# A change to a kernel

A Trainium2 kernel in raw Bass. Each change is traced through the code before it is run; then its result is given, and at the end why.

## The inputs

From the reference program:

~~~python
kernel_name = 'mk_prb_d2_jaxref_r4_9a1ab1'
~~~

The reference program's inputs, by name, type and shape:

~~~text
L0_attn_x: float32 [4, 1024, 256]
L0_attn_Wq: float32 [256, 256]
L0_attn_Wk: float32 [256, 256]
L0_attn_Wv: float32 [256, 256]
L0_ffn_Wr: float32 [256, 8]
L0_ffn_br: float32 [8]
L0_ffn_W1: float32 [8, 256, 1024]
L0_ffn_b1: float32 [8, 1024]
L0_ffn_W2: float32 [8, 1024, 256]
L0_ffn_b2: float32 [8, 256]
L1_attn_W_qkv: float32 [256, 768]
L1_attn_W_out: float32 [256, 256]
L1_ffn_W_r: float32 [256, 256]
L1_ffn_W_k: float32 [256, 256]
L1_ffn_W_v: float32 [256, 256]
L1_ffn_mu_r: float32 [256]
L1_ffn_mu_k: float32 [256]
~~~

## The kernel

This version passes the check below. Parts that the changes do not touch are left out, as marked.

~~~python
from contextlib import ExitStack
import concourse.bass as bass
from concourse import mybir
F32 = mybir.dt.float32
F32R = mybir.dt.float32r
F16 = mybir.dt.float16
BF16 = mybir.dt.bfloat16
I32 = mybir.dt.int32
U32 = mybir.dt.uint32
ALU = mybir.AluOpType
ACT = mybir.ActivationFunctionType
X = mybir.AxisListType.X
ds = bass.ds
P = 128
# ... lines 15 to 21 left out
        self.B, self.T, self.D = x.shape
        self.E, _, self.H = W1.shape
        self.N = self.B * self.T
        self.DC = self.D // P
        self.HC = self.H // P
        self.BT = self.T // P
# ... lines 28 to 42 left out
def constants(nc, s):
    ctx = s.ctx
    def sb(name, shape, dt=F32):
        return ctx.enter_context(nc.sbuf_tensor(name, shape, dt))
# ... lines 47 to 59 left out
    s.shared = sb("shared", [P, 2, 8 * s.D])
# ... lines 61 to 70 left out
    s.attending = [ctx.enter_context(nc.semaphore(n)) for n in (
        "score_mm", "max_done", "prob_ready", "prob_turned", "pT_hi", "pT_lo", "pv_mm", "inv_done", "attended")]
    s.ps = ctx.enter_context(nc.psum_tensor("ps", [P, 8, 512], F32))
# ... lines 74 to 76 left out
def rows_of(a):
    first = 0
# ... lines 79 to 95 left out
def load_weights(sp, s, W1, W2, e, raw, loaded):
    n = s.DC * s.H
    sp.dma_start(raw[:, 0:n].rearrange("p (c h) -> p c h", c=s.DC),
                 W1.rearrange("e (c p) h -> e p c h", p=P)[e]).then_inc(loaded[0], 16)
    sp.dma_start(raw[:, n:].rearrange("p (k d) -> p k d", k=s.HC),
                 W2.rearrange("e (k p) d -> e p k d", p=P)[e]).then_inc(loaded[1], 16)
def norm_route_attend(nc, s, x, Wq, Wk, Wv, Wr, br, b1, W1, W2, xn_rows):
    B, BT, NT, D, DC, E, K, T, MT = s.B, s.BT, s.NT, s.D, s.DC, s.E, s.K, s.T, s.MT
    ps = s.ps
    with ExitStack() as ctx:
        def sb(name, shape, dt=F32):
            return ctx.enter_context(nc.sbuf_tensor(name, shape, dt))
        def sem(name):
            return ctx.enter_context(nc.semaphore(name))
# ... lines 110 to 112 left out
        xh, xl = sb("xh", [P, 2, DC, T], F32R), sb("xl", [P, 2, DC, T], F32R)
# ... lines 114 to 119 left out
        row_sum, row_inv, neg_max = sb("row_sum", [P, BT]), sb("row_inv", [P, BT]), sb("neg_max", [P, BT])
# ... lines 121 to 158 left out
        x_loaded = [sem(f"x_loaded{n}") for n in range(len(UNITS))]
        w_loaded, small_loaded = sem("w_loaded"), sem("small_loaded")
        const_ready, numbers_ready = sem("const_ready"), sem("numbers_ready")
        block_found, row_found, tokens_scaled, table_mm, table_added, tabled = (sem(n) for n in (
            "block_found", "row_found", "tokens_scaled", "table_mm", "table_added", "tabled"))
        padded = sem("padded")
        wh_ready, wl_ready = sem("wh_ready"), sem("wl_ready")
        w_turned, wqkT_ready, folded, ah_ready, al_ready = (sem(n) for n in (
            "w_turned", "wqkT_ready", "folded", "ah_ready", "al_ready"))
        b1_ready = sem("b1_ready")
        stats_done, mv_done, std_done, rstd_done, shift_done, xn_ready = (sem(n) for n in (
            "stats_done", "mv_done", "std_done", "rstd_done", "shift_done", "xn_ready"))
        xn_stored = [sem(f"xn_stored{u}") for u in range(2)]
        turned, xnT_ready, lgT_mm, lgT_ready, lg_turned, lg_ready = (sem(n) for n in (
            "turned", "xnT_ready", "lgT_mm", "lgT_ready", "lg_turned", "lg_ready"))
        step = sem("step")
        centered, exp_done, picked, counted, routed = (sem(n) for n in (
            "centered", "exp_done", "picked", "counted", "routed"))
        xh_ready, xl_ready, proj_mm, proj_hi, proj_lo = s.projecting
        score_mm, max_done, prob_ready, prob_turned, pT_hi, pT_lo, pv_mm, inv_done, attended = s.attending
# ... lines 179 to 187 left out
        NS = len(STEPS)
        NZ = DC * (T // 512)
        NPROJ = NZ + BT // 2
# ... lines 191 to 203 left out
        def _(sp):
            xv = x.rearrange("b (i p) d -> b p i d", p=P)
            for n, (b, tiles) in enumerate(UNITS):
                sp.dma_start(s.x_acc[:, tiles[0] * D:(tiles[-1] + 1) * D].rearrange("p (i d) -> p i d", d=D),
                             xv[b][:, tiles[0] - b * BT:tiles[-1] + 1 - b * BT]).then_inc(x_loaded[n], 16)
                if n == 1:
                    sp.wait_ge(padded, 2)
                    sp.dma_start(wr[:, :, 0:E], Wr.rearrange("(c p) e -> p c e", p=P)).then_inc(small_loaded, 16)
# ... lines 212 to 214 left out
                    sp.dma_start(b1r[:, :], b1.rearrange("e (c p) -> (e c) p", p=P)).then_inc(small_loaded, 16)
                if n == 2:
                    for m, w in enumerate((Wq, Wk, Wv)):
                        sp.dma_start(w3[:, m], w.rearrange("(c p) e -> p c e", p=P)).then_inc(w_loaded, 16)
            for b in range(B):
                sp.wait_ge(xn_ready, b + 2)
                sp.dma_start(xn_rows.rearrange("(b i p) d -> b p i d", b=B, p=P)[b], xn(b)
                             ).then_inc(xn_stored[(0, 1, 1, 0)[b]], 16)
            for u in range(2):
                sp.wait_ge(xn_stored[u], 16 * (B // 2))
            sp.wait_ge(routed, 1)
# ... lines 226 to 263 left out
        def _(pe):
# ... lines 265 to 352 left out
            def attend(b, first, last):
# ... lines 354 to 386 left out
                def values(a):
# ... lines 388 to 390 left out
                    pe.wait_ge(attended, NS * b + a + 1)
# ... lines 392 to 400 left out
                for a in range(NS):
# ... lines 402 to 404 left out
                    if a == 0:
                        pe.wait_ge(attended, NS * b + 2)
# ... lines 407 to 422 left out
        def _(act):
# ... lines 424 to 436 left out
            def turned_out(b):
                for q in range(4):
                    act.wait_ge(turned, 4 * b + q + 1)
                    at = slice(q // 2 * 512, (q // 2 + 1) * 512)
                    act.activation(xnT(b, q % 2, at), ps[:, q, :], ACT.Copy).then_inc(xnT_ready, 1)
# ... lines 442 to 455 left out
            act.activation(s.b1T[:, :], ps[:, 7, 0:E * s.HC], ACT.Copy).then_inc(b1_ready, 1)
# ... lines 457 to 463 left out
            act.activation(wh[:, :, :], w3[:, 2], ACT.Copy).then_inc(wh_ready, 1)
# ... lines 465 to 469 left out
            act.activation(xh[:, 0], xnT_early[:, :, 0:T], ACT.Copy).then_inc(xh_ready, 1)
# ... lines 471 to 495 left out
            def attend(b, first, last):
# ... lines 497 to 503 left out
                def turned_hi(a):
                    act.wait_ge(prob_turned, NS * b + a + 1)
                    act.wait_ge(attended, NS * b + a + 1)
                    n = blocks_of(a)
                    act.activation(pTh[:, a % 2, 0:n, :].rearrange("p j q -> p (j q)"),
                                   ps[:, 4:6, :].rearrange("p h k -> p (h k)")[:, 0:n * P], ACT.Copy).then_inc(pT_hi, 1)
# ... lines 510 to 535 left out
        def _(dve):
            V = nc.vector
            dve.sem_inc(attended, 2)
# ... lines 539 to 583 left out
            V.scalar_tensor_tensor(al[:, :, :], ps[:, 7, :].rearrange("p (c d) -> p c d", c=DC), D ** -0.5,
                                   ah[:, :, :].bitcast(F32), ALU.mult, ALU.subtract).then_inc(al_ready, 1)
# ... lines 586 to 594 left out
            def project_lo(b, results):
                for n in results:
# ... lines 597 to 601 left out
                    else:
                        at = (slice(None), slice(2 * (n - NZ), 2 * (n - NZ) + 2), slice(None))
                        V.tensor_tensor(vl[at], ps[:, bank_of(n), :].rearrange("p (j d) -> p j d", j=2),
                                        vh[at].bitcast(F32), ALU.subtract).then_inc(proj_lo, 1)
# ... lines 606 to 611 left out
            V.tensor_tensor(R[0], lg, per_tile(col[:, 0, :]), ALU.subtract).then_inc(centered, 1)
# ... lines 613 to 741 left out
            def attend(b, first, last):
# ... lines 743 to 747 left out
                def turned_lo(a):
                    dve.wait_ge(pT_hi, NS * b + a + 1)
                    n = blocks_of(a)
                    V.tensor_tensor(pTl[:, a % 2, 0:n, :].rearrange("p j q -> p (j q)"),
                                    ps[:, 4:6, :].rearrange("p h k -> p (h k)")[:, 0:n * P],
                                    pTh[:, a % 2, 0:n, :].rearrange("p j q -> p (j q)").bitcast(F32),
                                    ALU.subtract).then_inc(pT_lo, 1)
                def add_attention(a):
# ... lines 756 to 765 left out
                    op.then_inc(attended, 1)
# ... lines 767 to 885 left out
def experts(nc, s, W1, W2, b1, b2, W_qkv, W_r, W_k, W_v, xn_rows, expert_out):
    D, DC, E, H, HC, MT = s.D, s.DC, s.E, s.H, s.HC, s.MT
    NQ = HC // 2
    ps = s.ps
    with ExitStack() as ctx:
        def sb(name, shape, dt=F32):
            return ctx.enter_context(nc.sbuf_tensor(name, shape, dt))
        def sem(name):
            return ctx.enter_context(nc.semaphore(name))
# ... lines 895 to 905 left out
        passed = sem("passed")
        b2_loaded = [sem(f"b2_loaded{u}") for u in range(4)]
        b1_loaded, rows_up, biased = sem("b1_loaded"), sem("rows_up"), sem("biased")
        w1_loaded = [s.raw_loaded[0], sem("w1_loaded_odd")]
        w2_loaded = [s.raw_loaded[1], sem("w2_loaded_odd")]
        y_stored = [sem(f"y_stored{u}") for u in range(2)]
        w1_hi, w1_lo, w2_hi, w2_lo = sem("w1_hi"), sem("w1_lo"), sem("w2_hi"), sem("w2_lo")
        rows_turned, xT_hi, xT_lo = sem("rows_turned"), sem("xT_hi"), sem("xT_lo")
        up_mm, relu_done, h_hi, h_lo, down_mm, y_done = (sem(n) for n in (
# ... lines 915 to 930 left out
        def _(sp):
            def load(tile):
                e = tile.expert(sp)
                if not tile.is_first():
                    if tile.lead is None:
                        sp.wait_ge(w1_lo, NQ * (tile.j - 1))
                        sp.wait_ge(w2_lo, NQ * (tile.j - 1))
# ... lines 938 to 942 left out
                if tile.lead is None:
                    sp.wait_ge(y_done, tile.j - (1 if tile.kind == 0 else 2))
                sp.dma_start(b2row[:, tile.b2_slot, :], b2[ds(e, 1), :].rearrange("e d -> (e d)").partition_broadcast(P)
                             ).then_inc(b2_loaded[tile.b2_slot], 16)
                if tile.lead == 1:
                    sp.dma_start(s.wqkv, W_qkv.rearrange("(c p) e -> p c e", p=P)).then_inc(s.later_loaded, 16)
                if tile.is_last():
                    sp.wait_ge(biased, 2 * s.COUNTS[2])
# ... lines 951 to 953 left out
            def store(tile):
                sp.wait_ge(y_done, tile.j + 1)
# ... lines 956 to 966 left out
            for u in range(2):
                sp.wait_ge(y_stored[u], 16 * (MT // 2))
# ... lines 969 to 1066 left out
        def _(act):
            def split(tile, q):
# ... lines 1069 to 1072 left out
                act.activation(w1h[:, u, :, cols], w1raw[u][:, :, cols], ACT.Copy).then_inc(w1_hi, 1)
            def turned_hi(tile):
                act.wait_ge(rows_turned, tile.j + 1)
                act.activation(xTh[:, :, 0:tile.size], turned_rows(tile), ACT.Copy).then_inc(xT_hi, 1)
            first = ExpertTile(s, None, 0)
# ... lines 1078 to 1089 left out
            def body(tile):
# ... lines 1091 to 1094 left out
                for w in range(tile.units):
# ... lines 1096 to 1105 left out
                    act.activation(hh[:, slot, 0:tile.width], h32[:, at, 0:tile.width], ACT.Copy).then_inc(h_hi, 1)
# ... lines 1107 to 1123 left out
        def _(dve):
            V = nc.vector
            def split1(tile, q):
                dve.wait_ge(w1_hi, NQ * tile.j + q + 1)
                cols = slice(q * H // NQ, (q + 1) * H // NQ)
                u = tile.parity
                V.tensor_tensor(w1l[:, u, :, cols], w1raw[u][:, :, cols], w1h[:, u, :, cols].bitcast(F32),
                                ALU.subtract).then_inc(w1_lo, 1)
            def split2(tile, q):
                ks = slice(2 * q, 2 * q + 2)
# ... lines 1134 to 1138 left out
                V.tensor_tensor(w2l[:, u, ks], w2raw[u][:, ks], w2h[:, u, ks].bitcast(F32), ALU.subtract
                                ).then_inc(w2_lo, 1)
            def turned_lo(tile):
                dve.wait_ge(xT_hi, tile.j + 1)
                at = (slice(None), slice(None), slice(0, tile.size))
                V.tensor_tensor(xTl[at], turned_rows(tile), xTh[at].bitcast(F32), ALU.subtract).then_inc(xT_lo, 1)
            first = ExpertTile(s, None, 0)
            split1(first, 0)
            turned_lo(first)
            for q in range(1, NQ):
                split1(first, q)
# ... lines 1150 to 1167 left out
            def one_block(tile):
# ... lines 1169 to 1174 left out
                for half in range(2):
                    dve.wait_ge(h_hi, tile.unit + half + 1)
                    V.scalar_tensor_tensor(hl[:, half, :], ps[:, 2 + half, :], 0.0, hh[:, half, :].bitcast(F32),
                                           ALU.max, ALU.subtract).then_inc(h_lo, 1)
# ... lines 1179 to 1183 left out
            def body(tile):
# ... lines 1185 to 1189 left out
                for w in range(tile.units):
                    slot = w % 4
                    dve.wait_ge(h_hi, tile.unit + w + 1)
                    at = slice(0, tile.width)
                    V.tensor_tensor(hl[:, slot, at], h32[:, slot % 2, at], hh[:, slot, at].bitcast(F32), ALU.subtract
# ... lines 1195 to 1199 left out
                    if later is None:
                        if w in (1, 2):
                            dve.wait_ge(kh_ready, 2 * s.B - 3 + w)
                            V.tensor_tensor(kl[:, :, key_half(w - 1)], s.xnT_last[:, :, key_half(w - 1)],
                                            kh[:, :, key_half(w - 1)].bitcast(F32), ALU.subtract).then_inc(kl_ready, 1)
# ... lines 1205 to 1221 left out
            expert_tiles(dve, s, body)
def combine_and_layer1(nc, s, expert_out, W_out, mu_r, mu_k, rope_cos, rope_sin, out):
    B, BT, D, DC, T, K = s.B, s.BT, s.D, s.DC, s.T, s.K
    HD = rope_cos.shape[1]
    HP = P // HD
    NG = BT // 2
    LOADS = 1 + 2 * DC + 2
    HB = T // 2
    ps = s.ps
    with ExitStack() as ctx:
        def sb(name, shape, dt=F32):
            return ctx.enter_context(nc.sbuf_tensor(name, shape, dt))
        def sem(name):
            return ctx.enter_context(nc.semaphore(name))
# ... lines 1236 to 1239 left out
        xnT = sb("xnT1", [P, DC, T + 1])
        qk = sb("qk", [P, 2, 2, 2 * D])
        with ExitStack() as attention_only:
            def parts(name, shape):
                return [attention_only.enter_context(nc.sbuf_tensor(name + half, shape, F32R)) for half in "hl"]
            zh, zl = parts("z_last_", [P, DC, T])
            vh, vl = parts("v_last_", [P, BT, D])
            pTh, pTl = parts("pT_last_", [P, 2, BT, P])
        kh, kl = s.last_keys
# ... lines 1249 to 1258 stand in the diff
        qT = xkT
# ... lines 1260 to 1266 stand in the diff
        wT = sb("wT", [P, 3, DC, D])
        mu, rest_of_mu = sb("mu", [P, 2, DC]), sb("rest_of_mu", [P, 2, DC])
        cos, sin = sb("cos", [P, BT, HD]), sb("sin", [P, BT, HD])
        den = sb("den", [P, 2, 2, DC, HP])
        loaded, const_ready, weights_turned, weights_ready, passed = (sem(n) for n in (
            "loaded", "const_ready1", "weights_turned", "weights_ready", "passed1"))
        first_added, combined = sem("first_added"), sem("combined")
        stats_done, mv_done, std_done, rstd_done, shift_done, xn_ready = (sem(n) for n in (
            "stats_done1", "mv_done1", "std_done1", "rstd_done1", "shift_done1", "xn_ready1"))
        turned, xnT_ready, mu_ready = sem("turned1"), sem("xnT_ready1"), sem("mu_ready")
        k_scaled, r_scaled, k_mixed, r_mixed = sem("k_scaled"), sem("r_scaled"), sem("k_mixed"), sem("r_mixed")
        qkv_mm, qkv_out, rotated, straight_done, summed, clipped, exp_done, feat_done = (sem(n) for n in (
            "qkv_mm", "qkv_out", "rotated", "straight_done", "summed", "clipped", "exp_done1", "feat_done"))
# ... lines 1280 to 1285 stand in the diff
        out_mm, out_added, final, stored = (sem(n) for n in ("out_mm", "out_added", "final", "stored"))
        gate_added, last_final, copied = sem("gate_added"), sem("last_final"), sem("copied")
        _, kl_ready, proj_mm, proj_hi, proj_lo = s.projecting
        score_mm, max_done, prob_ready, prob_turned, pT_hi, pT_lo, pv_mm, inv_done, attended = s.attending
# ... lines 1290 to 1300 left out
        def turns(b, u):
            i, size, count = units(b)[u]
            return [(c, 2 * u + c, slice(0, size * P), slice(i * P, (i + size) * P), 2 * (count - 1) + c + 1)
# ... lines 1304 to 1306 left out
        LAST = B - 1
        NS = len(STEPS)
        NZ = DC * (T // 512)
        NPROJ = NZ + BT // 2
        PROJECTED, ATTENDED = NPROJ * LAST, NS * LAST
# ... lines 1312 to 1318 left out
            return z[:, n // 2, n % 2 * 512:(n % 2 + 1) * 512]
        def v_pair(v, n):
            return v[:, 2 * (n - NZ):2 * (n - NZ) + 2, :]
        block = ctx.enter_context(nc.Block())
        @block.sync
        def _(sp):
            sp.dma_start(wout[:, :, :], W_out.rearrange("(c p) e -> p c e", p=P)).then_inc(loaded, 16)
            for n, m in enumerate((mu_r, mu_k)):
                for c in range(DC):
                    sp.dma_start(mu[:, n, c:c + 1], m[c * P:(c + 1) * P].rearrange("(p a) -> p a", a=1)
                                 ).then_inc(loaded, 16)
            sp.dma_start(cos[:, :, :], rope_cos.rearrange("(i p) f -> p i f", p=P)).then_inc(loaded, 16)
            sp.dma_start(sin[:, :, :], rope_sin.rearrange("(i p) f -> p i f", p=P)).then_inc(loaded, 16)
            rows_out = out.rearrange("b (i p) d -> b p i d", p=P)
            for b in range(B - 1):
                sp.wait_ge(final, NG * b + NG)
                sp.dma_start(rows_out[b], x_tile(b * BT, BT).rearrange("p (i d) -> p i d", d=D)).then_inc(stored, 16)
            b = B - 1
            for n in range(NG):
                sp.wait_ge(last_final, n + 1)
                sp.dma_start(rows_out[b][:, 2 * n:2 * n + 2], x_tile(b * BT + 2 * n, 2).rearrange(
                    "p (i d) -> p i d", d=D)).then_inc(stored, 16)
            sp.wait_ge(stored, 16 * (B - 1 + NG))
        @block.gpsimd
        def _(pool):
            def gather_beside(b):
                beside = [(qkv_mm, NG * b + n + 1) for n in range(NG)]
                beside += [(k_mm, 4 * b + 1), (k_mm, 4 * b + 3), (r_mm, NG * b + 1), (r_mm, NG * b + 3)]
                for start, size, count in units(b):
                    pool.wait_ge(combined, count)
                    for i in range(start, start + size):
                        product, count = beside[i]
                        pool.wait_ge(product, count)
# ... lines 1352 to 1367 left out
            pool.affine_select(out=heads, in_=heads, compare_op=ALU.is_ge, fill=0.0, base=0,
                               pattern=[[-HD, HP], [0, HD]], channel_multiplier=1).then_inc(const_ready, 1)
            pool.wait_ge(const_ready, 4)
            pool.affine_select(out=heads, in_=heads, compare_op=ALU.is_gt, fill=0.0, base=HD,
                               pattern=[[HD, HP], [0, HD]], channel_multiplier=-1).then_inc(const_ready, 1)
# ... lines 1373 to 1375 left out
            beside_last += [(score_mm, ATTENDED + 1), (score_mm, ATTENDED + 2), (score_mm, ATTENDED + 3),
                            (pv_mm, ATTENDED + 1)]
            for i in range(1, BT):
                product, count = beside_last[i - 1]
                pool.wait_ge(product, count)
# ... lines 1381 to 1393 left out
            pool.wait_ge(loaded, 16 * LOADS)
# ... lines 1395 to 1399 left out
        def _(pe):
# ... lines 1401 to 1415 left out
            def product(dst, lhsT, rhs):
                pe.matmul(dst, lhsT(0), rhs(0), start=True, stop=False)
                return pe.matmul(dst, lhsT(1), rhs(1), start=False, stop=True)
            def product_of_parts(dst, ah, al, bh, bl):
                for c in range(DC):
                    pe.matmul(dst, ah(c), bh(c), start=(c == 0), stop=False)
                    pe.matmul(dst, ah(c), bl(c), start=False, stop=False)
                    mm = pe.matmul(dst, al(c), bh(c), start=False, stop=(c == DC - 1))
                return mm
            def tile_of(i):
                return slice(i * P, (i + 1) * P)
            def half_of(h):
                return slice(h * HB, (h + 1) * HB)
# ... lines 1429 to 1432 left out
            def project(results):
                for n in results:
# ... lines 1435 to 1437 left out
                    if n < NZ:
                        m, half = n // 2, n % 2
                        pe.wait_ge(kl_ready, LAST + half + 1)
                        at = slice(half * 512, (half + 1) * 512)
                        for c in range(DC):
                            mm = three(bank, ah[:, c, tile_of(m)], al[:, c, tile_of(m)], kh[:, c, at], kl[:, c, at],
# ... lines 1444 to 1465 left out
            def turn_rows(a):
                pe.wait_ge(prob_ready, ATTENDED + a + 1)
                if a == 0:
                    pe.wait_ge(weights_ready, 1)
                if a > 0:
                    pe.wait_ge(pT_lo, ATTENDED + a)
# ... lines 1472 to 1477 left out
            def values(a):
                pe.wait_ge(pT_lo, ATTENDED + a + 1)
                if a == 0:
                    pe.wait_ge(proj_lo, PROJECTED + NPROJ)
                pe.wait_ge(attended, ATTENDED + a + 1)
# ... lines 1483 to 1488 left out
            def attend_last():
                project(range(NPROJ - 1))
                scores(0)
                for a in range(NS):
# ... lines 1493 to 1497 left out
                    if a == 0:
                        pe.wait_ge(attended, ATTENDED + 2)
# ... lines 1500 to 1505 left out
            def body(b, first, last):
                pe.wait_ge(out_added, NG * b + NG - 1)
                for n in range(NG):
                    if first and n < 2:
                        pe.wait_ge(attended, ATTENDED + NS + 1 + n)
# ... lines 1511 to 1516 left out
                    for j in range(2):
                        i = 2 * n + j
                        ah, al = (lambda c: xh[:, c, tile_of(i)]), (lambda c: xl[:, c, tile_of(i)])
                        product_of_parts(ps[:, (4 + 3 * n + j) % 8, :], ah, al,
                                         lambda c: wqkvh[:, c, 0:2 * D], lambda c: wqkvl[:, c, 0:2 * D])
                        mm = product_of_parts(ps[:, (6 + 3 * n) % 8, j * D:(j + 1) * D], ah, al,
# ... lines 1523 to 1526 left out
                for n in range(4):
# ... lines 1528 to 1530 left out
                    product(ps[:, n, :], lambda c: wT[:, 1, c, tile_of(m)], lambda c: xkT[:, c, half_of(h)]
# ... lines 1532 to 1534 left out
                for n in range(NG):
                    for j in range(2):
                        mm = product(ps[:, 4 + n, j * D:(j + 1) * D], lambda c: xrT[:, c, tile_of(2 * n + j)],
                                     lambda c: wT[:, 0, c, :])
                    mm.then_inc(r_mm, 1)
                for n in range(4):
# ... lines 1541 to 1544 left out
                    for i in range(4):
                        mm = pe.transpose(ps[:, n, tile_of(i)], feat[:, 4 * h + i, tile_of(c)], s.ident[:, :])
                    mm.then_inc(qT_mm, 1)
                pe.wait_ge(gate_ready, NG * b + 2)
                for c in range(DC):
                    for i in range(BT):
                        for q in range(NQ):
                            of = slice(D + c * P + q * Q, D + c * P + (q + 1) * Q)
# ... lines 1553 to 1555 left out
                def mix_values(pairs):
                    for n in pairs:
                        if n == 2:
                            pe.wait_ge(qT_ready, 4 * b + 2)
                        for j in range(2):
                            mm = product(ps[:, (6 + n) % 8, j * D:(j + 1) * D],
                                         lambda c: act_k[:, c, tile_of(2 * n + j)], lambda c: wT[:, 2, c, :])
                        mm.then_inc(v_mm, 1)
                def quotients(pairs):
                    for n in pairs:
                        if n >= 2:
                            pe.wait_ge(gated, NG * b + 2 * (n - 1))
                        for i in (2 * n, 2 * n + 1):
                            for c in range(DC):
                                mm = pe.matmul(ps[:, (2 + i) % 8, c * (P + HP):(c + 1) * (P + HP)],
                                               qT[:, c, tile_of(i)], kv[:, c, :], start=True, stop=True)
                        mm.then_inc(nd_mm, 1)
# ... lines 1573 to 1589 stand in the diff
                mix_values(range(3))
                pe.wait_ge(qT_ready, 4 * b + 4)
                pe.wait_ge(kv_ready, b + 1)
                quotients([0, 1])
# ... lines 1594 to 1605 left out
            pe.wait_ge(loaded, 16 * LOADS)
            sequences(pe, body)
        @block.scalar
        def _(act):
            def deviation(b, u):
                i, size, count = units(b)[u]
                act.wait_ge(mv_done, count)
                at = slice(i, i + size)
# ... lines 1614 to 1621 left out
            def turned_out(b, u):
                for c, bank, cols, tokens, count in turns(b, u):
                    act.wait_ge(turned, count)
                    at = slice(1 + tokens.start, 1 + tokens.stop)
                    act.activation(xnT[:, c, at], ps[:, bank, cols], ACT.Copy).then_inc(xnT_ready, 1)
                    act.wait_ge(xnT_ready, count)
                    act.activation(xh[:, c, tokens], xnT[:, c, at], ACT.Copy).then_inc(xh_ready, 1)
            def scaled(b):
                act.wait_ge(xnT_ready, all_turned(b))
                for dst, m, done in ((xkT, 1, k_scaled), (xrT, 0, r_scaled)):
                    for c in range(DC):
                        op = act.activation(dst[:, c, :], xnT[:, c, 1:T + 1], ACT.Identity, scale=mu[:, m, c:c + 1])
                    op.then_inc(done, 1)
            def project_hi(results):
                for n in results:
                    act.wait_ge(proj_mm, PROJECTED + n + 1)
                    if n < NZ:
                        act.activation(z_half(zh, n), ps[:, bank_of(n), :], ACT.Copy).then_inc(proj_hi, 1)
                    else:
                        act.activation(v_pair(vh, n), pair_of_tiles(ps[:, bank_of(n), :]), ACT.Copy
                                       ).then_inc(proj_hi, 1)
            def softmax(a):
                act.wait_ge(max_done, ATTENDED + a + 1)
                for q, i, _ in rows_of(a):
                    op = act.activation(prob[:, a % 2, 512 * q:512 * q + (i + 1) * P], score_columns(a, q, i), ACT.Exp,
                                        bias=neg_max[:, i:i + 1], accum_out=row_sum[:, i:i + 1])
                op.then_inc(prob_ready, 1)
            def turned_hi(a):
                act.wait_ge(prob_turned, ATTENDED + a + 1)
                act.wait_ge(attended, ATTENDED + a + 1)
                act.activation(pTh[:, a % 2, 0:blocks_of(a), :].rearrange("p j q -> p (j q)"), turned_columns(a), ACT.Copy
                               ).then_inc(pT_hi, 1)
            act.wait_ge(weights_turned, 1)
            act.activation(wT[:, 0:2].rearrange("p n c d -> p n (c d)"), ps[:, 4:6, :], ACT.Copy)
            act.activation(wT[:, 2].rearrange("p c d -> p (c d)"), ps[:, 6, :], ACT.Copy, scale=0.5
# ... lines 1657 to 1659 left out
            act.activation(wqkvh[:, :, :], s.wqkv, ACT.Copy).then_inc(wh_ready, 1)
# ... lines 1661 to 1674 left out
                    deviation(0, 1)
            act.wait_ge(const_ready, 3)
            turned_out(0, 0)
# ... lines 1678 to 1683 stand in the diff
                    act.wait_ge(summed, NG * b + n + 1 + 2)
                    act.activation(two, straight[:, n % 2], ACT.Relu, scale=-1.0).then_inc(clipped, 1)
                    act.wait_ge(clipped, NG * b + n + 1)
                    act.activation(two, two, ACT.Exp, scale=-1.0).then_inc(exp_done, 1)
                if not first:
                    act.wait_ge(nd_mm, NG * b)
                scaled(b)
                for n in range(NG):
                    act.wait_ge(qkv_mm, NG * b + n + 1)
                    act.wait_ge(summed, NG * b + n + 1)
                    for j in range(2):
                        bank = ps[:, (4 + 3 * n + j) % 8, :]
                        act.activation(qk[:, n % 2, j, 0:D], bank[:, 0:D], ACT.Copy, scale=HD ** -0.5)
                        act.activation(qk[:, n % 2, j, D:2 * D], bank[:, D:2 * D], ACT.Copy)
                    act.activation(v1[:, 2 * n:2 * n + 2].rearrange("p j c q f -> p (j c q) f")[:, :, 0:Q],
                                   ps[:, (6 + 3 * n) % 8, :].rearrange("p (g f) -> p g f", f=Q), ACT.Copy
# ... lines 1700 to 1702 left out
                def relu(n):
                    act.wait_ge(k_mm, 4 * b + n + 1)
                    m, h = n // 2, n % 2
                    at = act_k[:, m, h * HB:(h + 1) * HB]
                    act.activation(at, ps[:, n, :], ACT.Relu).then_inc(k_out, 1)
                def square(n):
                    act.wait_ge(k_out, 4 * b + n + 1)
                    m, h = n // 2, n % 2
                    at = act_k[:, m, h * HB:(h + 1) * HB]
                    act.activation(at, at, ACT.Square).then_inc(squared, 1)
                relu(0)
                features(NG - 1)
                for n in range(1, 4):
                    relu(n)
                if not first:
                    act.wait_ge(final, NG * b)
# ... lines 1719 to 1724 left out
                for n in range(4):
                    act.wait_ge(qT_mm, 4 * b + n + 1)
                    h, c = n // 2, n % 2
                    act.activation(qT[:, c, h * HB:(h + 1) * HB], ps[:, n, :], ACT.Copy).then_inc(qT_ready, 1)
                if not last:
                    deviation(b + 1, 0)
                    normalized(b + 1, 0)
                for m in range(4):
                    h, c = m // 2, m % 2
# ... lines 1734 to 1740 stand in the diff
                    act.wait_ge(r_mixed, b + 1)
                    turned_out(b + 1, 0)
                    turned_out(b + 1, 1)
            sequences(act, body)
        @block.vector
        def _(dve):
# ... lines 1747 to 1749 left out
            def turned_lo(b, u):
                for c, _, _, tokens, count in turns(b, u):
                    dve.wait_ge(xh_ready, count)
                    V.tensor_tensor(xl[:, c, tokens], xnT[:, c, 1 + tokens.start:1 + tokens.stop],
                                    xh[:, c, tokens].bitcast(F32), ALU.subtract).then_inc(xl_ready, 1)
# ... lines 1755 to 1781 left out
            def scales(b, u):
                i, size, count = units(b)[u]
                at = slice(i, i + size)
# ... lines 1785 to 1789 left out
            def project_lo(results):
                for n in results:
                    dve.wait_ge(proj_hi, PROJECTED + n + 1)
                    if n < NZ:
                        V.tensor_tensor(z_half(zl, n), ps[:, bank_of(n), :], z_half(zh, n).bitcast(F32), ALU.subtract
                                        ).then_inc(proj_lo, 1)
                    else:
                        V.tensor_tensor(v_pair(vl, n), pair_of_tiles(ps[:, bank_of(n), :]), v_pair(vh, n).bitcast(F32),
                                        ALU.subtract).then_inc(proj_lo, 1)
            def row_max(a):
                dve.wait_ge(score_mm, ATTENDED + a + 1)
                for q, i, _ in rows_of(a):
                    op = V.tensor_reduce(neg_max[:, i:i + 1], score_columns(a, q, i), X, ALU.max, negate=True)
                op.then_inc(max_done, 1)
            def rows_lo(a):
                dve.wait_ge(pT_hi, ATTENDED + a + 1)
                n = blocks_of(a)
                V.tensor_tensor(pTl[:, a % 2, 0:n, :].rearrange("p j q -> p (j q)"), turned_columns(a),
                                pTh[:, a % 2, 0:n, :].rearrange("p j q -> p (j q)").bitcast(F32), ALU.subtract
                                ).then_inc(pT_lo, 1)
            def add_attention(a):
                for q, i, _ in rows_of(a):
                    op = V.reciprocal(row_inv[:, i:i + 1], row_sum[:, i:i + 1])
                op.then_inc(inv_done, 1)
                dve.wait_ge(inv_done, ATTENDED + a + 1)
                dve.wait_ge(pv_mm, ATTENDED + a + 1)
                for q, i, _ in rows_of(a):
                    op = V.scalar_tensor_tensor(x_tile(LAST * BT + i), ps[:, 6 + a % 2, q * D:(q + 1) * D],
                                                row_inv[:, i:i + 1], x_tile(LAST * BT + i), ALU.mult, ALU.add)
                op.then_inc(attended, 1)
            project_lo(range(3))
            dve.wait_ge(wh_ready, 1)
            V.tensor_tensor(wqkvl[:, :, :], s.wqkv, wqkvh[:, :, :].bitcast(F32), ALU.subtract).then_inc(wl_ready, 1)
# ... lines 1823 to 1848 left out
            def body(b, first, last):
                def mix(dst, m, scaled, done):
                    dve.wait_ge(scaled, b + 1)
                    for c in range(DC):
                        op = V.scalar_tensor_tensor(dst[:, c, :], xnT[:, c, 0:T], rest_of_mu[:, m, c:c + 1],
                                                    dst[:, c, :], ALU.mult, ALU.add)
                    op.then_inc(done, 1)
                def turn_by_position(n):
# ... lines 1857 to 1866 left out
                    for half in range(2):
                        to = slice(half * HD // 2, (half + 1) * HD // 2)
                        fro = slice((1 - half) * HD // 2, (2 - half) * HD // 2)
# ... lines 1870 to 1879 left out
                mix(xkT, 1, k_scaled, k_mixed)
                mix(xrT, 0, r_scaled, r_mixed)
                turn_by_position(0)
                for n in range(1, NG):
                    turn_by_position(n)
                    feature(n - 1)
                feature(NG - 1)
                def apply_gate(n):
                    dve.wait_ge(v_mm, NG * b + n + 1)
                    at = gate[:, 2 * n:2 * n + 2, :]
                    V.scalar_tensor_tensor(at, at, 1.0, pair_of_tiles(ps[:, (6 + n) % 8, :]), ALU.add, ALU.mult
                                           ).then_inc(gated, 1)
                def divide(n):
                    dve.wait_ge(nd_mm, NG * b + n + 1)
                    two = slice((2 + 2 * n) % 8, (2 + 2 * n) % 8 + 2)
                    nd = ps[:, two, 0:DC * (P + HP)].rearrange("p j (c f) -> p j c f", c=DC)
                    V.tensor_scalar(den[:, n % 2], nd[:, :, :, P:P + HP], 1e-6, None, ALU.max).then_inc(den_step, 1)
                    dve.wait_ge(den_step, 2 * (NG * b + n) + 1)
                    V.reciprocal(den[:, n % 2], den[:, n % 2]).then_inc(den_step, 1)
                    dve.wait_ge(den_step, 2 * (NG * b + n) + 2)
                    for j in range(2):
                        op = V.tensor_tensor(att[:, 2 * n + j, :].rearrange("p (c h f) -> p c h f", c=DC, f=HD),
                                             nd[:, j, :, 0:P].rearrange("p c (h f) -> p c h f", f=HD),
                                             den[:, n % 2, j].unsqueeze(3).to_broadcast([P, DC, HP, HD]), ALU.mult)
                    op.then_inc(att_ready, 1)
# ... lines 1905 to 1908 left out
                for c in range(DC):
# ... lines 1910 to 1912 left out
                    op = V.tensor_scalar(kv[:, c, P:P + HP], head_of[:, :], ps[:, 4 + c, Q:Q + 1], None, ALU.mult)
# ... lines 1914 to 1916 left out
                    scales(b + 1, 0)
                apply_gate(0)
                apply_gate(1)
                divide(0)
# ... lines 1921 to 1930 stand in the diff
                    if n == NG - 1 and not last:
                        turned_lo(b + 1, 0)
                    dve.wait_ge(out_mm, NG * b + n + 1)
# ... lines 1934 to 1936 left out
                                    ).then_inc(last_final if last else out_added, 1)
                if not last:
                    turned_lo(b + 1, 1)
# ... lines 1940 to 1945 stand in the diff
    s = Shapes(t["L0_attn_x"], t["L0_ffn_W1"])
    xn_rows = nc.dram_tensor("xn_rows", [s.N, s.D], F32, kind="Internal").ap()
    expert_out = nc.dram_tensor("expert_out", [s.ROWS, s.D], F32, kind="Internal").ap()
    with ExitStack() as ctx:
# ... lines 1950 to 1957 left out
        with (nc.sbuf_tensor("key_last_h", [P, s.DC, s.T], F32R) as kh,
              nc.sbuf_tensor("key_last_l", [P, s.DC, s.T], F32R) as kl):
            s.last_keys = kh, kl
        s.mixed = [later.enter_context(nc.sbuf_tensor(n, [P, s.DC, s.T], F32)) for n in ("xkT", "xrT")]
# ... lines 1962 to 1970 left out
def _rope_tables(T, D):
# ... lines 1972 to 1974 left out
    freqs = (_np.arange(T, dtype=_np.float32)[:, None] * inv.astype(_np.float32)[None, :]).astype(_np.float32)
# ... lines 1976 to 1978 left out
def kernel(**inputs):
# ... lines 1980 to 1983 left out
    _, T, D = inputs["L0_attn_x"].shape
    cos, sin = _rope_tables(T, D)
# ... lines 1986 to 1994 left out
~~~

## The check

Each version is built for the chip and then run in the instruction-level simulator with its race detector on. The run must end, and the outputs must be finite and agree with the reference within bounds. A version can fail by a data race, a semaphore race, a deadlock, NaN or inf, wrong values, a read of memory that it has not written, or a refusal by the build. The simulator fills memory that was never written with NaN and refuses most reads of bytes that still belong to an earlier tile.

## Change 1, to the kernel above

~~~diff
--- before.py
+++ after.py
@@ -1249,10 +1249,10 @@
         xkT, xrT = s.mixed
         feat = sb("feat", [P, BT, 2 * D])
         act_k, gate = sb("act_k", [P, DC, T]), sb("gate", [P, BT, D])
-        oT, att = sb("oT", [P, DC, T]), sb("att", [P, BT, D])
+        oTh, att = sb("oTh", [P, DC, T], F32R), sb("att", [P, BT, D])
         prob = qk[:, :, :, :].rearrange("p u j e -> p u (j e)")
         ah, al, wh, wl = (s.folded[:, n] for n in range(4))
-        row_sum, row_inv, neg_max = sb("row_sum1", [P, BT]), sb("row_inv1", [P, BT]), sb("neg_max1", [P, BT])
+        row_sum, row_inv, neg_max = (att[:, n, 0:BT] for n in range(3))
         rot, straight = (s.shared[:, n, :].rearrange("p (u j d) -> p u j d", u=2, j=2) for n in range(2))
         Q, NQ = 32, P // 32
         v1 = sb("v1", [P, BT, DC, NQ, Q + 1])
@@ -1260,7 +1260,8 @@
         kv = sb("kv", [P, DC, P + HP])
         same_head, head_of = sb("same_head", [P, P]), sb("head_of", [P, HP])
         picked = sb("picked", [P, BT, K], U32)
-        wout = sb("wout", [P, DC, D])
+        wout = att[:, BT - DC:, :]
+        wouth, woutl = sb("wouth", [P, DC, D], F32R), sb("woutl", [P, DC, D], F32R)
         wqkvh, wqkvl = sb("wqkvh", [P, DC, 3 * D], F32R), sb("wqkvl", [P, DC, 3 * D], F32R)
         xh = sb("xh1", [P, DC, T], F32R)
         xl = s.folded[:, :, :, :].rearrange("p n c d -> p (n c d)").rearrange("p (c t) -> p c t", c=DC)
@@ -1280,6 +1281,7 @@
         k_mm, k_out, squared, r_mm, gate_ready = (sem(n) for n in ("k_mm", "k_out", "squared", "r_mm", "gate_ready"))
         qT_mm, qT_ready, kv_mm, kv_ready, v_mm, gated = (sem(n) for n in (
             "qT_mm", "qT_ready", "kv_mm", "kv_ready", "v_mm", "gated"))
+        wout_hi, wout_lo, oT_lo = sem("wout_hi"), sem("wout_lo"), sem("oT_lo")
         nd_mm, den_step, att_ready, att_turned, oT_ready = (sem(n) for n in (
             "nd_mm", "den_step", "att_ready", "att_turned", "oT_ready"))
         wh_ready, wl_ready, xh_ready, xl_ready = (sem(n) for n in ("wh_ready1", "wl_ready1", "xh_ready1", "xl_ready1"))
@@ -1573,17 +1575,20 @@
                 def turn_attention(h):
                     pe.wait_ge(att_ready, NG * b + 2 * (h + 1))
                     if h:
-                        pe.wait_ge(oT_ready, 4 * b + 2)
+                        pe.wait_ge(oT_lo, 4 * b + 2)
                     for c in range(DC):
                         for i in range(4):
                             mm = pe.transpose(ps[:, 2 + c, tile_of(i)], att[:, 4 * h + i, tile_of(c)], s.ident[:, :])
                         mm.then_inc(att_turned, 1)
                 def project_out(h):
-                    pe.wait_ge(oT_ready, 4 * b + 2 * (h + 1))
+                    pe.wait_ge(wout_lo, 1)
+                    pe.wait_ge(oT_lo, 4 * b + 2 * (h + 1))
                     for n in (2 * h, 2 * h + 1):
                         for j in range(2):
-                            mm = product(ps[:, 4 + n, j * D:(j + 1) * D], lambda c: oT[:, c, tile_of(2 * n + j)],
-                                         lambda c: wout[:, c, :])
+                            at = tile_of(2 * n + j)
+                            mm = product_of_parts(ps[:, 4 + n, j * D:(j + 1) * D], lambda c: oTh[:, c, at],
+                                                  lambda c: xh[:, c, at], lambda c: wouth[:, c, :],
+                                                  lambda c: woutl[:, c, :])
                         mm.then_inc(out_mm, 1)
                 pe.wait_ge(squared, 4 * b + 4)
                 pe.wait_ge(gate_ready, NG * b + NG)
@@ -1678,6 +1683,7 @@
             normalized(0, 1)
             turned_out(0, 1)
             act.wait_ge(loaded, 16 * LOADS)
+            act.activation(wouth[:, :, :], wout[:, :, :], ACT.Copy).then_inc(wout_hi, 1)
             def body(b, first, last):
                 def features(n):
                     two = feat[:, 2 * n:2 * n + 2, :]
@@ -1734,7 +1740,7 @@
                     if m == 2 and not last:
                         deviation(b + 1, 1)
                     act.wait_ge(att_turned, 4 * b + m + 1)
-                    act.activation(oT[:, c, h * HB:(h + 1) * HB], ps[:, 2 + c, :], ACT.Copy).then_inc(oT_ready, 1)
+                    act.activation(oTh[:, c, h * HB:(h + 1) * HB], ps[:, 2 + c, :], ACT.Copy).then_inc(oT_ready, 1)
                     if m == 3 and not last:
                         normalized(b + 1, 1)
                 if not last:
@@ -1921,10 +1927,18 @@
                 divide(1)
                 apply_gate(2)
                 apply_gate(3)
+                def turned_attention_lo(h):
+                    for c in range(DC):
+                        dve.wait_ge(oT_ready, 4 * b + 2 * h + c + 1)
+                        at = slice(h * HB, (h + 1) * HB)
+                        V.tensor_tensor(xh[:, c, at], ps[:, 2 + c, :], oTh[:, c, at].bitcast(F32), ALU.subtract
+                                        ).then_inc(oT_lo, 1)
+                turned_attention_lo(0)
+                divide(2)
+                divide(3)
                 if not last:
                     measure(b + 1, 1)
-                divide(2)
-                divide(3)
+                turned_attention_lo(1)
                 if not last:
                     scales(b + 1, 1)
                 for n in range(NG):
@@ -1940,6 +1954,8 @@
             dve.wait_ge(loaded, 16 * LOADS)
             V.tensor_scalar(rest_of_mu[:, :, :], mu[:, :, :], -1.0, 1.0, ALU.mult, ALU.add).then_inc(mu_ready, 1)
             dve.wait_ge(mu_ready, 1)
+            dve.wait_ge(wout_hi, 1)
+            V.tensor_tensor(woutl[:, :, :], wout[:, :, :], wouth[:, :, :].bitcast(F32), ALU.subtract).then_inc(wout_lo, 1)
             dve.wait_ge(const_ready, 6)
             sequences(dve, body)
 def build(nc, t, out):
~~~

### Trace

1. The hunks, in order.
- Allocation: `oT` becomes `oTh` in F32R; `row_sum`, `row_inv` and `neg_max` become views `att[:, n, 0:BT]`, n = 0..2.
- `wout` becomes `att[:, BT - DC:, :]`; `wouth` and `woutl` are added.
- Semaphores `wout_hi`, `wout_lo` and `oT_lo` are added.
- PE: `turn_attention` waits `oT_lo`; `project_out` waits `wout_lo` and `oT_lo`, and uses three products with `xh` as the low part.
- ACT: `wouth` is copied from `wout` after `loaded`; `oTh` is written in place of `oT`.
- DVE: `turned_attention_lo` writes `xh` from PSUM banks 2 and 3; `divide(2)` and `divide(3)` move ahead of `measure`.
- DVE: `woutl` is written before `sequences`.

2. Shapes. `ps[:, 4:6, :]`, 1024 columns, fills `wT[:, 0:2]`, which is 2·DC·D elements, so DC·D = 512. With DC = D/128 this gives D = 256 and DC = 2. `feat[:, 4 * h + i, ...]` with h < 2 and i < 4 gives BT = 8, so T = 1024. `att` is then 8 tiles of 256 fp32, 8192 bytes per partition. `wout` is tiles 6 and 7, bytes 6144 to 8191. The statistics are 32 bytes each at 0, 1024 and 2048.

3. New operands. `wouth`, `oTh` and `xh` are F32R, written by ACT Copy or DVE subtract from fp32, the form used throughout. `woutl` is declared `sb("woutl", [P, DC, D], F32R)`. The DVE `turned_attention_lo` has one PSUM input (`ps[:, 2 + c, :]`) and one SBUF input, within the limit of one PSUM tensor that the Trainium skill's PSUM page gives. All start at partition 0. Legal.

4. The output split. Could the new waits form a cycle? For b = 0, `turn_attention(0)` needs `att_ready` 2, from `divide(0)` and `divide(1)`, which precede `turned_attention_lo(0)` on DVE. ACT then raises `oT_ready` to 1 and 2 and DVE raises `oT_lo` to 1 and 2. `project_out(0)` needs `oT_lo` 2. `turn_attention(1)` needs `att_ready` 4, from `divide(2)` and `divide(3)`, ahead of `turned_attention_lo(1)`, which waits for `oT_ready` 3 and 4. For b = 1 the targets are `oT_lo` 6 and 8. No cycle in the printed lines. For banks 2 and 3, the PE rewrites only after `oT_lo`, which follows both the ACT and the DVE read; ACT's Copy increments `oT_ready` before DVE reads the same bank. Closed.

5. `xh` as low part. Within a sequence, the qkv products read `xh` before `qkv_mm`, which feeds the features and on to `att_ready`, so the DVE write comes after those reads. The next `turned_out(b + 1, ...)` rewrites `xh` after `turned`, a PE increment whose place against `project_out(1)` is in left-out lines. Nothing is decided here.

6. `wout` against `att` itself. ACT reads it after `loaded`, then `wout_hi`; DVE waits `wout_hi` and writes `woutl`, all before `sequences`. `divide(3)` writes tiles 6 and 7 later on DVE, after waits that come round through the PE. Within `att` alone this holds.

7. But whose bytes are `att`'s during the last attention? `zh, zl`, `vh, vl` and `pTh, pTl` are opened inside `with ExitStack() as attention_only:`, which closes before `feat` is allocated. Their sizes: `z` [DC, T] 8 KiB each, `v` [BT, D] 8 KiB each, `pT` [2, BT, P] 8 KiB each, 48 KiB in all. The tensors opened next: `feat` 8·512·4 = 16 KiB, `act_k` 8, `gate` 8, `oTh` 8, `att` 8, again exactly 48 KiB. Handed out in order, `feat` lies on `zh, zl`, `act_k` on `vh`, `gate` on `vl`, `oTh` on `pTh` and `att` on `pTl`. The same idiom puts `xkT, xrT` on `key_last_h, key_last_l`. The five tensors are exactly the ones the printed lines first write in the sequences, after attention; the old `row_sum`, `wout` and the like were allocated beyond those 48 KiB.

8. Test against `rows_lo` and the DMA. `sp.dma_start(wout[:, :, :], ...)` is the first instruction of the sync queue, with no wait. It now lands on `att` bytes 6144 to 8191, that is `pTl` slot 1, blocks 4 to 7 (a slot is 4096 bytes, a block 512). DVE `rows_lo(a)` writes `pTl[:, a % 2, 0:n, :]` with n = `blocks_of(a)`; `turned_columns` covers banks 4 and 5, up to 8 blocks. An odd step with more than 4 blocks writes those bytes, and PE `values(a)` reads `pTl`. The first waits on `loaded` printed for ACT and DVE come after this attention (`act.wait_ge(loaded, 16 * LOADS)` after `turned_out(0, 1)`, DVE's just before `sequences`). Nothing printed orders the DMA write with DVE's writes or the PE's reads. As the DMA page of the Trainium skill has it, only the full completion semaphore says the data landed.

9. The statistics have the same trouble. `neg_max` at byte 2048 is slot 0, block 4, columns 0 to 7; `row_sum` at byte 0 is slot 0, block 0. `rows_lo(0)` overwrites `row_sum` entries that ACT's `accum_out` wrote and that `add_attention` reads for the reciprocal. ACT's `softmax` for a later step can also write `row_sum` while the PE reads slot 0 of `pTl` in `values`: `softmax(a)` waits only on `max_done`. So both a race and wrong numbers follow.

10. Is the finding dependent on an unseen line? The placement rests on the allocator reusing the closed scope in order, for which the matching 48 KiB and the late use of the five tensors speak. `STEPS` is left out, but row tile 7 alone spans 8 blocks, and the statistics collide with slot 0 at any step.

11. Weighing. The split, its waits and its banks hold as far as printed. The aliasing of early-written `wout` and statistics onto `att`, which shares storage with `pTl`, leaves a DMA and three engines unordered on the same bytes. The race should be met before any output is compared; wrong values come second. The forecast is a data race.

Verdict before the run: it fails with a data race (chance of passing: 8 in 100).

### Result

The version failed with a data race.

~~~text
RaceCondition: Single-core race (core 0)
WRITE(pT_last_l) without proper synchronization with prior op READ(att) which is Activation instruction #609, but this WRITE is only synchronized with Activation instructions through #608.
Prior Instruction I-8213 : ACT Activation wait:S[max_done]>=20 out=[dt.float32@qk_set+1024:[[2048, 128], [1, 896]], dt.float32@att_set+6:[[2048, 128], [1, 1]]] in=[dt.float32@ps_set+1024:[[4096, 128], [1, 896]], dt.float32@att_set+518:[[2048, 128], [1, 1]], 1, 0] func=ActivationFunctionType.Exp  update:S[prob_ready]++1
Current Instruction I-8743 : DVE TensorTensor wait:S[pT_hi]>=19 out=[dt.float32r@pT_last_l_set:[[2048, 128], [1, 1024]]] in=[dt.float32@ps_set+2048:[[4096, 128], [1, 1024]], dt.float32@pT_last_h_set:[[2048, 128], [1, 1024]]] op=AluOpType.subtract  update:S[pT_lo]++1
~~~

## Why change 1 failed

Another version passed the same check. Against the failing version (the hunks that bear on the fault; 5 others are left out):

~~~diff
--- before.py
+++ after.py
@@ -1252,7 +1252,7 @@
         oTh, att = sb("oTh", [P, DC, T], F32R), sb("att", [P, BT, D])
         prob = qk[:, :, :, :].rearrange("p u j e -> p u (j e)")
         ah, al, wh, wl = (s.folded[:, n] for n in range(4))
-        row_sum, row_inv, neg_max = (att[:, n, 0:BT] for n in range(3))
+        row_sum, row_inv, neg_max = sb("row_sum1", [P, BT]), sb("row_inv1", [P, BT]), sb("neg_max1", [P, BT])
         rot, straight = (s.shared[:, n, :].rearrange("p (u j d) -> p u j d", u=2, j=2) for n in range(2))
         Q, NQ = 32, P // 32
         v1 = sb("v1", [P, BT, DC, NQ, Q + 1])
@@ -1324,13 +1324,14 @@
         block = ctx.enter_context(nc.Block())
         @block.sync
         def _(sp):
-            sp.dma_start(wout[:, :, :], W_out.rearrange("(c p) e -> p c e", p=P)).then_inc(loaded, 16)
             for n, m in enumerate((mu_r, mu_k)):
                 for c in range(DC):
                     sp.dma_start(mu[:, n, c:c + 1], m[c * P:(c + 1) * P].rearrange("(p a) -> p a", a=1)
                                  ).then_inc(loaded, 16)
             sp.dma_start(cos[:, :, :], rope_cos.rearrange("(i p) f -> p i f", p=P)).then_inc(loaded, 16)
             sp.dma_start(sin[:, :, :], rope_sin.rearrange("(i p) f -> p i f", p=P)).then_inc(loaded, 16)
+            sp.wait_ge(attended, ATTENDED + NS + 2)
+            sp.dma_start(wout, W_out.rearrange("(c p) e -> p c e", p=P)).then_inc(wout_loaded, 16)
             rows_out = out.rearrange("b (i p) d -> b p i d", p=P)
             for b in range(B - 1):
                 sp.wait_ge(final, NG * b + NG)
@@ -1716,6 +1716,9 @@
                     m, h = n // 2, n % 2
                     at = act_k[:, m, h * HB:(h + 1) * HB]
                     act.activation(at, at, ACT.Square).then_inc(squared, 1)
+                if first:
+                    act.wait_ge(wout_loaded, 16)
+                    act.activation(wouth[:, :, :], wout[:, :, :], ACT.Copy).then_inc(wout_hi, 1)
                 relu(0)
                 features(NG - 1)
                 for n in range(1, 4):
@@ -1890,6 +1893,10 @@
                     turn_by_position(n)
                     feature(n - 1)
                 feature(NG - 1)
+                if first:
+                    dve.wait_ge(wout_hi, 1)
+                    V.tensor_tensor(woutl[:, :, :], wout[:, :, :], wouth[:, :, :].bitcast(F32), ALU.subtract
+                                    ).then_inc(wout_lo, 1)
                 def apply_gate(n):
                     dve.wait_ge(v_mm, NG * b + n + 1)
                     at = gate[:, 2 * n:2 * n + 2, :]
~~~

The new views `row_sum, row_inv, neg_max = (att[:, n, 0:BT] for n in range(3))` put live attention statistics in `att`. The message shows `att` sharing bytes with `pT_last_l`, which was opened in the closed `attention_only` scope.

The prior op is `softmax`: its bias `att_set+518` is 2·256+6, so `neg_max` column 6, and its accumulator `att_set+6` is `row_sum` column 6. The current op is `rows_lo`, writing 1024 elements from the start of `pT_last_l`, which covers both.

`max_done` 20 against `pT_hi` 19 makes the read one step later than the write. `rows_lo(a)` waits only for `turned_hi(a)`, likely Activation #608, and nothing holds it behind the `softmax(a+1)` read in #609. The deciding rule, a write needing order after a prior read, comes from the message.

The repair gives the three statistics their own `sb` tensors. That cures the pair; it does not merely hide it.

A chip would be harmed too (not run). By the code, `rows_lo(0)` also overwrites the `row_sum` words that `add_attention(0)` reads next, on any schedule. In the first kernel the separate `row_sum1`, `row_inv1` and `neg_max1` gave protection.

The trace in hindsight. Step 7 decided it, by deducing that `att` lies on `pTl`; step 9 applied that to the statistics and noted that `softmax(a)` waits only on `max_done`. The reported pair is `neg_max` against `rows_lo`, where step 9 spelled out the `row_sum` collisions; the cause is the same. Step 7 overstates one support: the printed lines also first write `den` and `kv` in the sequences, so its five tensors are not exactly those written there; the placement does not depend on it. Step 7 rested on a guess about allocator order, which the message settles for `att` and `pT_last_l`. Steps 5 and 8 leaned on left-out lines. The second fault of step 8, the unwaited `wout` load into slot 1, was not reported. The passing version lacks it: `sp.wait_ge(attended, ATTENDED + NS + 2)` holds the load until the last attention is added, and `wout_loaded` then gates the split.

To carry over. When a change turns separate tensors into views of a tensor allocated after a closed scope, check which earlier tensor may share those bytes and whether the new contents are live while that tensor is still written.
